# A change to a kernel

A Trainium2 kernel in raw Bass. Each change is traced through the code before it is run; then its result is given, and at the end why.

## The inputs

From the reference program:

~~~python
kernel_name = 'mk_adj_preln_d1_adj_r2_ddd8a1'
~~~

The reference program's inputs, by name, type and shape:

~~~text
x: float32 [64, 128, 128]
adj: float32 [64, 128, 128]
L0_gnn_w_se: float32 [3, 128]
L0_gnn_b_se: float32 [3]
L0_gnn_conv1_w: float32 [128, 128, 1]
L0_gnn_bn1_g: float32 [128]
L0_gnn_bn1_b: float32 [128]
L0_gnn_bn1_m: float32 [128]
L0_gnn_bn1_v: float32 [128]
L0_gnn_conv2_w: float32 [128, 128, 17]
L0_gnn_bn2_g: float32 [128]
L0_gnn_bn2_b: float32 [128]
L0_gnn_bn2_m: float32 [128]
L0_gnn_bn2_v: float32 [128]
L0_gnn_w_msg: float32 [128, 128]
L0_gnn_b_msg: float32 [128]
L0_gnn_w_ih: float32 [384, 256]
L0_gnn_b_ih: float32 [384]
L0_gnn_w_hh: float32 [384, 128]
L0_gnn_b_hh: float32 [384]
~~~

## The kernel

This version passes the check below. Parts that the changes do not touch are left out, as marked.

~~~python
from contextlib import ExitStack
import concourse.bass as bass
from concourse import mybir
F32 = mybir.dt.float32
F32R = mybir.dt.float32r
BF16 = mybir.dt.bfloat16
ALU = mybir.AluOpType
ACT = mybir.ActivationFunctionType
AX = mybir.AxisListType
EPS = 1e-5
GB = 4
QUAD = 32
def gnn_block(nc, x, adj, w_se, b_se, conv1_w, bn1_g, bn1_b, bn1_m, bn1_v, conv2_w, bn2_g, bn2_b, bn2_m, bn2_v,
              w_msg, b_msg, w_ih, b_ih, w_hh, b_hh, out):
    NB, N, D = x.shape
    NSE = w_se.shape[0]
    TAPS = conv2_w.shape[2]
    HALF = TAPS // 2
    NG = NB // GB
    GC = GB * N
# ... lines 21 to 23 left out
    UOFF = 2
    UPAD = UN + 5
    ctx = ExitStack()
    with ctx:
        def sb(name, shape, dt=F32):
            return ctx.enter_context(nc.sbuf_tensor(name, shape, dt))
        def sem(name):
            return ctx.enter_context(nc.semaphore(name))
        NVEC = 14 + NSE
        vecs = sb("vecs", [NVEC, D])
        vcol = sb("vcol", [D, NVEC])
# ... lines 35 to 38 left out
        gru_b = sb("gru_b", [D, 4])
# ... lines 40 to 42 left out
        c2_nat = sb("c2_nat", [D, D * TAPS])
        c2_sums = sb("c2_sums", [D, HALF, D])
# ... lines 45 to 51 stand in the diff
        w_lo = sb("w_lo", [D, NMAT, D], F32R)
        w_ms = sb("w_ms", [D, MS])
        ident = sb("ident", [128, 128])
# ... lines 55 to 57 left out
        x_all = sb("x_all", [N, NB, D])
        adj_in = [sb(f"adj_in{p}", [N, GB, N]) for p in range(2)]
        adj_T = sb("adj_T", [N, GC])
# ... lines 61 to 69 left out
        x_norm = sb("x_norm", [N, GB, D])
        h_f = [sb(f"h_f{p}", [D, GC]) for p in range(2)]
# ... lines 72 to 78 stand in the diff
        a1_lo = [sb(f"a1_lo{p}", [D, 3, GB, UPAD], F32R) for p in range(2)]
        ms_b = sb("ms_b", [N, GB, MS])
# ... lines 81 to 89 left out
        edge = sb("edge", [N, GC])
        edge_m = sb("edge_m", [N, GC])
        nmp_hi = [sb(f"nmp_hi{p}", [D, GC], F32R) for p in range(2)]
        nmp_lo = [sb(f"nmp_lo{p}", [D, GC], F32R) for p in range(2)]
# ... lines 94 to 98 left out
        conv_f = sb("conv_f", [D, GC])
        conv_hi = sb("conv_hi", [D, GC], F32R)
# ... lines 101 to 112 stand in the diff
        B_CA, B_CB, B_R, B_Z, B_HN, B_N, B_F0, B_F1 = range(8)
        vecs_in, msgw_in, c1_in, c2_in, gruw_in, bias_in = (sem(n) for n in (
            "vecs_in", "msgw_in", "c1_in", "c2_in", "gruw_in", "bias_in"))
        x_in = [sem(f"x_in{p}") for p in range(2)]
        adj_in_sem = [sem(f"adj_in_sem{p}") for p in range(2)]
        out_done = [sem(f"out_done{p}") for p in range(2)]
        const_set = sem("const_set")
# ... lines 120 to 126 stand in the diff
        parts_ready = sem("parts_ready")
        parts2_ready = sem("parts2_ready")
        mean_ready = sem("mean_ready")
        vareps_ready = sem("vareps_ready")
        rstd_ready = sem("rstd_ready")
        xnorm_ready = sem("xnorm_ready")
# ... lines 133 to 139 stand in the diff
        msb_ready = sem("msb_ready")
        msg_ready = sem("msg_ready")
# ... lines 142 to 145 left out
        dlT_ready, drT_ready = sem("dlT_ready"), sem("drT_ready")
        adjT_ready = sem("adjT_ready")
        dist_done = sem("dist_done")
        edge_ready, edgem_ready = sem("edge_ready"), sem("edgem_ready")
        nmp_done, nmphi_ready, nmplo_ready = sem("nmp_done"), sem("nmphi_ready"), sem("nmplo_ready")
        q0_done, q1_done, q2_done = sem("q0_done"), sem("q1_done"), sem("q2_done")
        q0_ready, q1_ready = sem("q0_ready"), sem("q1_ready")
        hq0_ready, q01_ready, hq01_ready = sem("hq0_ready"), sem("q01_ready"), sem("hq01_ready")
# ... lines 154 to 163 stand in the diff
                eng.wait_ge(s, value)
# ... lines 165 to 190 stand in the diff
        @block.sync
        def _(sp):
            def load_adj(g, p):
                for i in range(N // QUAD):
                    rows = slice(i * QUAD, (i + 1) * QUAD)
                    src = adj[bass.ds(g * GB, GB), :, rows].rearrange("b (j c) a -> c b j a", c=QUAD)
# ... lines 197 to 229 stand in the diff
            pool.memset(halves[:, :], -0.5).then_inc(const_set, 1)
            pool.wait_ge(const_set, 2)
            pool.affine_select(out=ident[:, :], in_=ident[:, :], compare_op=ALU.not_equal, fill=1.0, base=0,
                               pattern=[[-1, 128]], channel_multiplier=1).then_inc(const_set, 1)
            pool.wait_ge(const_set, 3)
            pool.tensor_copy(ident_b[:, :], ident[:, :]).then_inc(const_set, 1)
            pool.dma_start(bias_row[:, 0:D], b_msg.partition_broadcast(N)).then_inc(bias_in, 16)
            pool.dma_start(bias_row[:, D:D + NSE], b_se.partition_broadcast(N)).then_inc(bias_in, 16)
            def norm_rstd(g):
                wait(pool, vareps_ready, g + 1)
                pool.tensor_tensor(rstd[:, :], var_eps[:, :], halves[:, 0:GB], ALU.pow).then_inc(rstd_ready, 1)
            def conv_parts(g):
                h_even, h_odd = (pairs_out(h_s[:, :])[:, :, :, e] for e in range(2))
                wait(pool, hs_ready, g + 1)
                wait(pool, convf_ready, 2 * g)
                wait(pool, q0_ready, g + 1)
                pool.tensor_tensor(h_q0[:, :, :], h_even, q0[:, :, 0:N // 2], ALU.add).then_inc(hq0_ready, 1)
                wait(pool, q1_ready, g + 1)
# ... lines 248 to 278 stand in the diff
                act.activation(w_hi[:, mats[0]:mats[-1] + 1, :], bank[chunk_bank[c]][:, 0:len(mats) * D],
                               ACT.Copy).then_inc(w_hi_ready, 1)
            def h_copies(g, p):
# ... lines 282 to 284 left out
                act.activation(h_f[p][:, :], bank[B_F0][:, :], ACT.Relu).then_inc(hf_ready, 1)
                wait(act, hf_ready, g + 1)
                act.activation(h_hi[p][:, :], h_f[p][:, :], ACT.Copy).then_inc(hhi_ready, 1)
            def conv1_out(g):
# ... lines 289 to 291 left out
                act.activation(a1_f[:, :, 1:N + 1], by_graph(bank[B_F1][:, :]), ACT.Relu, bias=bn_shift[:, 0:1],
                               scale=bn_scale[:, 0:1]).then_inc(a1f_ready, 1)
            def a1_high(g, p):
                wait(act, a1f_ready, g + 1)
                wait(act, q2_done, g - 1)
                act.activation(a1_hi[p][:, 0:2, :, UOFF:UOFF + UN],
                               a1_f[:, :, :].rearrange("p b (u e) -> p e b u", e=2), ACT.Copy).then_inc(a1hi_ready, 1)
            def a1_sum_high(g, p):
                wait(act, a1sum_ready, g + 1)
                act.activation(a1_hi[p][:, 2, :, UOFF:UOFF + UN], a1_sum[:, :, :], ACT.Copy).then_inc(a1shi_ready, 1)
            def message_relu(g):
                wait(act, msb_ready, 2 * (g + 1))
                wait(act, nmp_done, g)
                act.activation(msg[:, :, :], ms_b[:, :, 0:D], ACT.Relu).then_inc(msg_ready, 1)
            def dist_right(g):
                wait(act, distT_done, g + 1)
                wait(act, dist_done, g)
                act.activation(dist_rT[:, :], bank[B_F1][:, 0:N // 2].bitcast(BF16), ACT.Copy).then_inc(drT_ready, 1)
            def edges(g):
                wait(act, dist_done, g + 1)
                wait(act, edgem_ready, g)
                act.activation(edge[:, :], bank[B_Z][:, :], ACT.Exp).then_inc(edge_ready, 1)
            def nmp_high(g, p):
                wait(act, nmp_done, g + 1)
                wait(act, gru_n_done, g - 1)
                act.activation(nmp_hi[p][:, :], bank[B_F0][:, :], ACT.Copy).then_inc(nmphi_ready, 1)
# ... lines 318 to 325 stand in the diff
                src = bank[conv_bank(p, 0)][:, 0:GB * QCOLS[0]].rearrange("p (b u) -> p b u", b=GB)
                act.activation(q0[:, :, :], src[:, :, 0:UN], ACT.Copy, scale=bn_scale[:, 1:2]).then_inc(q0_ready, 1)
            def q1_scaled(g, p):
                wait(act, q1_done, g + 1)
                wait(act, convf_ready, 2 * g)
                src = bank[conv_bank(p, 1)][:, 0:GB * QCOLS[1]].rearrange("p (b u) -> p b u", b=GB)
                act.activation(q1[:, :, :], src, ACT.Copy, scale=bn_scale[:, 1:2]).then_inc(q1_ready, 1)
            def conv_high(g):
# ... lines 334 to 400 stand in the diff
                dve.memset(t[:, :, :, 0:UOFF].bitcast(F32), 0.0).then_inc(dve_const, 1)
                dve.memset(t[:, :, :, UOFF + UN:UPAD].bitcast(F32), 0.0).then_inc(dve_const, 1)
# ... lines 403 to 410 left out
            for k, (a, b) in enumerate(PAIRS):
# ... lines 412 to 415 left out
            def x_stats(g, p):
# ... lines 417 to 440 left out
            def h_low(g, p):
                wait(dve, hhi_ready, g + 1)
                dve.tensor_tensor(h_lo[p][:, :], h_f[p][:, :], h_hi[p][:, :].bitcast(F32), ALU.subtract
                                  ).then_inc(hlo_ready, 1)
# ... lines 445 to 453 left out
            def a1_sum_low(g, p):
                wait(dve, a1shi_ready, g + 1)
                dve.tensor_tensor(a1_lo[p][:, 2, :, UOFF:UOFF + UN], a1_sum[:, :, :],
                                  a1_hi[p][:, 2, :, UOFF:UOFF + UN].bitcast(F32), ALU.subtract
                                  ).then_inc(a1slo_ready, 1)
# ... lines 459 to 499 left out
            def dist_left(g):
                wait(dve, distT_done, g + 1)
                dve.tensor_tensor(dist_lT[:, :, :], bank[B_F0][:, 0:N // 2].bitcast(BF16).unsqueeze(1).broadcast_to([128, GB, N]),
                                  quad_mask[:, :, :], ALU.mult).then_inc(dlT_ready, 1)
            def adj_transposed(g, p):
                wait(dve, adj_in_sem[p], N // QUAD * moved(g, p))
                dve.transpose(adj_T[:, :], adj_in[p][:, :, :].rearrange("n b m -> n (b m)")).then_inc(adjT_ready, 1)
            def masked_edges(g):
                wait(dve, adjT_ready, g + 1)
                wait(dve, edge_ready, g + 1)
                dve.tensor_tensor(edge_m[:, :], adj_T[:, :], edge[:, :], ALU.mult).then_inc(edgem_ready, 1)
            def nmp_low(g, p):
                wait(dve, nmphi_ready, g + 1)
                dve.tensor_tensor(nmp_lo[p][:, :], bank[B_F0][:, :], nmp_hi[p][:, :].bitcast(F32), ALU.subtract
                                  ).then_inc(nmplo_ready, 1)
            def conv_even(g):
                wait(dve, hq0_ready, g + 1)
                wait(dve, q1_ready, g + 1)
                dve.tensor_tensor(pairs_out(conv_f[:, :])[:, :, :, 0], h_q0[:, :, :], q1[:, :, :], ALU.add
                                  ).then_inc(convf_ready, 1)
            def conv_odd(g, p):
                wait(dve, hq01_ready, g + 1)
                wait(dve, q2_done, g + 1)
                src = bank[conv_bank(p, 2)][:, 0:GB * QCOLS[2]].rearrange("p (b u) -> p b u", b=GB)
                dve.scalar_tensor_tensor(pairs_out(conv_f[:, :])[:, :, :, 1], src, bn_scale[:, 1:2], h_q01[:, :, :],
                                         ALU.mult, ALU.add).then_inc(convf_ready, 1)
            def conv_low(g):
# ... lines 527 to 558 stand in the diff
                dve.tensor_tensor(w_lo[:, part, :],
                                  bank[chunk_bank[c]][:, 0:len(chunks[c]) * D].rearrange("p (m d) -> p m d", d=D),
                                  w_hi[:, part, :].bitcast(F32), ALU.subtract).then_inc(w_lo_ready, 1)
            x_stats(0, 0)
            dve.wait_ge(msgT_done, 1)
# ... lines 564 to 570 stand in the diff
            dve.tensor_copy(w_ms[:, D:D + NSE], vcol[:, 14:NVEC]).then_inc(w_ms_ready, 1)
            dve.tensor_tensor(gru_s[:, :], vcol[:, 8:10], vcol[:, 11:13], ALU.add).then_inc(bn_chain, 1)
            dve.tensor_scalar(gru_b[:, 2:3], vcol[:, 13:14], 0.5, None, ALU.mult).then_inc(bn_chain, 1)
            dve.tensor_copy(gru_b[:, 3:4], vcol[:, 10:11]).then_inc(bn_chain, 1)
            dve.wait_ge(bn_chain, 3)
            dve.tensor_scalar(gru_b[:, 0:2], gru_s[:, :], 0.5, None, ALU.mult).then_inc(bn_chain, 1)
            dve.wait_ge(bn_rstd_ready, 2)
            dve.tensor_tensor(bn_scale[:, :], vcol[:, 0:8:4], bn_rstd[:, :], ALU.mult).then_inc(bn_chain, 1)
            dve.wait_ge(bn_chain, 5)
# ... lines 580 to 644 stand in the diff
                pe.matmul(out, w_hi[:, mat, :], hi, start=start, stop=False)
                pe.matmul(out, w_hi[:, mat, :], lo, start=False, stop=False)
                last = pe.matmul(out, w_lo[:, mat, :], hi, start=False, stop=stop)
                if done is not None:
                    last.then_inc(done, 1)
            def conv2_taps(g, p, k, first, last):
# ... lines 651 to 656 left out
                dst = bank[conv_bank(p, k)][:, 0:GB * QCOLS[k]].rearrange("p (b u) -> p b u", b=GB)
# ... lines 658 to 668 left out
                for j in order[first:last]:
# ... lines 670 to 674 left out
                    cols = slice(lo + start + shift + UOFF, hi + start + shift + UOFF)
                    mat = SUMS + j if k == 2 and j < HALF else CONV2 + 2 * j + parity
# ... lines 677 to 679 left out
            def h_transposes(g):
                wait(pe, xnorm_ready, GB * (g + 1))
                wait(pe, nmplo_ready, g)
                for b in range(GB):
                    t = pe.transpose(bank[B_F0][:, b * N:(b + 1) * N], x_norm[:, b, :], ident[:, :])
                t.then_inc(hT_done, 1)
            def conv1(g, p):
                wait(pe, hhi_ready, g + 1)
                wait(pe, hlo_ready, g + 1)
                wait(pe, drT_ready, g)
                split_product(bank[B_F1][:, :], CONV1, h_hi[p][:, :], h_lo[p][:, :], True, True, conv1_done)
# ... lines 691 to 697 stand in the diff
                                      h_f[p][:, (k * half + b) * N:(k * half + b + 1) * N], w_ms[:, :],
                                      start=True, stop=True)
                    m.then_inc(msg_done, 1)
            def dist_transposes(g):
                wait(pe, dist_in_ready, DIST_OPS * (g + 1))
                wait(pe, a1f_ready, g + 1)
                pe.transpose(bank[B_F0][:, 0:N // 2].bitcast(BF16), dist_l[:, :, :].rearrange("n b k -> n (b k)"),
                             ident_b[:, :])
                pe.transpose(bank[B_F1][:, 0:N // 2].bitcast(BF16), dist_r[:, :, :].rearrange("n b k -> n (b k)"),
                             ident_b[:, :]
                             ).then_inc(distT_done, 1)
            def distances(g):
                wait(pe, dlT_ready, g + 1)
                wait(pe, drT_ready, g + 1)
                wait(pe, tz_ready, g - 1)
                for b in range(GB):
                    m = pe.matmul(bank[B_Z][:, b * N:(b + 1) * N], dist_lT[:, b, :], dist_rT[:, :],
                                  start=True, stop=True)
                m.then_inc(dist_done, 1)
            def aggregate(g):
# ... lines 718 to 720 left out
                for b in range(GB):
# ... lines 722 to 760 stand in the diff
                if earlier:
                    pe.wait_ge(w_lo_ready, earlier[-1] + 1)
# ... lines 763 to 819 stand in the diff
                conv2_taps(g, p, 1, 4, 8)
# ... lines 821 to 840 stand in the diff
def kernel(**inputs):
# ... lines 842 to 853 left out
~~~

## The check

Each version is built for the chip and then run in the instruction-level simulator with its race detector on. The run must end, and the outputs must be finite and agree with the reference within bounds. A version can fail by a data race, a semaphore race, a deadlock, NaN or inf, wrong values, a read of memory that it has not written, or a refusal by the build. The simulator fills memory that was never written with NaN and refuses most reads of bytes that still belong to an earlier tile.

## Change 1, to the kernel above

~~~diff
--- before.py
+++ after.py
@@ -45,7 +45,6 @@
         msg_nat = sb("msg_nat", [D, D])
         ih_nat = sb("ih_nat", [D, 3, 2 * D])
         hh_nat = sb("hh_nat", [D, 3, D])
-        hhn_half = sb("hhn_half", [D, D])
         CONV1, CONV2, SUMS, HH = 0, 1, 1 + TAPS, 1 + TAPS + HALF
         IH, NMAT = HH + 3, HH + 9
         w_hi = sb("w_hi", [D, NMAT, D], F32R)
@@ -72,7 +71,7 @@
         h_hi = [sb(f"h_hi{p}", [D, GC], F32R) for p in range(2)]
         h_lo = [sb(f"h_lo{p}", [D, GC], F32R) for p in range(2)]
         h_s = sb("h_s", [D, GC])
-        h_keep = sb("h_keep", [D, GC])
+        h_half = sb("h_half", [D, GC])
         a1_f = sb("a1_f", [D, GB, NPAD])
         a1_sum = sb("a1_sum", [D, GB, UN])
         a1_hi = [sb(f"a1_hi{p}", [D, 3, GB, UPAD], F32R) for p in range(2)]
@@ -101,12 +100,12 @@
         conv_lo = sb("conv_lo", [D, GC], F32R)
         t_r = sb("t_r", [D, GC])
         t_z = sb("t_z", [D, GC])
-        r2 = sb("r2", [D, GC])
+        hh_n = sb("hh_n", [D, GC])
         hn = sb("hn", [D, GC])
         n_pre = sb("n_pre", [D, GC])
         n_gate = sb("n_gate", [D, GC])
-        diff = sb("diff", [D, GC])
-        zdiff = sb("zdiff", [D, GC])
+        z_h = sb("z_h", [D, GC])
+        z_n = sb("z_n", [D, GC])
         gru = sb("gru", [D, GC])
         y = [sb(f"y{p}", [N, GB, D]) for p in range(2)]
         bank = [ctx.enter_context(nc.psum_tensor(f"bank{k}", [128, GC], F32)) for k in range(8)]
@@ -120,7 +119,7 @@
         dve_const = sem("dve_const")
         vecT_done, vcol_ready, bn_rstd_ready, bn_chain = (sem(n) for n in (
             "vecT_done", "vcol_ready", "bn_rstd_ready", "bn_chain"))
-        c2_sums_ready, hhn_ready = sem("c2_sums_ready"), sem("hhn_ready")
+        c2_sums_ready = sem("c2_sums_ready")
         msgT_done, w_ms_ready = sem("msgT_done"), sem("w_ms_ready")
         wT_done, w_hi_ready, w_lo_ready = sem("wT_done"), sem("w_hi_ready"), sem("w_lo_ready")
         stats_ready = sem("stats_ready")
@@ -133,7 +132,7 @@
         hT_done = sem("hT_done")
         hf_ready, hhi_ready, hlo_ready = sem("hf_ready"), sem("hhi_ready"), sem("hlo_ready")
         conv1_done = sem("conv1_done")
-        hs_ready, hkeep_ready = sem("hs_ready"), sem("hkeep_ready")
+        hs_ready, hhalf_ready = sem("hs_ready"), sem("hhalf_ready")
         a1f_ready, a1hi_ready, a1lo_ready = sem("a1f_ready"), sem("a1hi_ready"), sem("a1lo_ready")
         a1sum_ready, a1shi_ready, a1slo_ready = sem("a1sum_ready"), sem("a1shi_ready"), sem("a1slo_ready")
         msg_done = sem("msg_done")
@@ -154,10 +153,10 @@
         convf_ready, convhi_ready, convlo_ready = sem("convf_ready"), sem("convhi_ready"), sem("convlo_ready")
         gru_hn_done, gru_r_done, gru_z_done, gru_n_done = (sem(n) for n in (
             "gru_hn_done", "gru_r_done", "gru_z_done", "gru_n_done"))
-        tr_ready, tz_ready, r2_ready, hn_ready, npre_ready = (sem(n) for n in (
-            "tr_ready", "tz_ready", "r2_ready", "hn_ready", "npre_ready"))
-        ngate_ready, diff_ready, zdiff_ready, gru_ready = (sem(n) for n in (
-            "ngate_ready", "diff_ready", "zdiff_ready", "gru_ready"))
+        tr_ready, tz_ready, hhn_ready, hn_ready, npre_ready = (sem(n) for n in (
+            "tr_ready", "tz_ready", "hhn_ready", "hn_ready", "npre_ready"))
+        zh_ready, ngate_ready, zn_ready, gru_ready = (sem(n) for n in (
+            "zh_ready", "ngate_ready", "zn_ready", "gru_ready"))
         outT_done, y_ready = sem("outT_done"), sem("y_ready")
         def wait(eng, s, value):
             if not (isinstance(value, int) and value <= 0):
@@ -165,26 +164,31 @@
         def moved(g, p):
             return 8 * g + 16 - 8 * p
         def groups(eng, iteration):
-            iteration(0, 0, True, False)
-            iteration(1, 1, False, False)
+            iteration(1, 1, False)
             with eng.Fori(1, NG // 2 - 1) as pair:
-                iteration(2 * pair, 0, False, False)
-                iteration(2 * pair + 1, 1, False, False)
-            iteration(NG - 2, 0, False, False)
-            iteration(NG - 1, 1, False, True)
+                iteration(2 * pair, 0, False)
+                iteration(2 * pair + 1, 1, False)
+            iteration(NG - 2, 0, False)
+            iteration(NG - 1, 1, True)
+        def column_parts(last):
+            if not last:
+                return [(0, slice(0, GC))]
+            return [(k, slice(k * GC // 2, (k + 1) * GC // 2)) for k in range(2)]
         def by_graph(ap):
             return ap.rearrange("p (b n) -> p b n", b=GB)
         def pairs_out(ap):
             return ap.rearrange("p (b u e) -> p b u e", b=GB, e=2)
         chunks = [[CONV1]] + [list(range(k, min(k + GB, NMAT))) for k in range(CONV2, NMAT, GB)]
-        EARLY = sum(c[0] < HH for c in chunks)
-        chunk_bank = [(B_CA, B_CB, B_N)[c % 3] if c < EARLY else B_N for c in range(len(chunks))]
+        chunk_bank = [(B_R, B_CB, B_N)[c % 3] for c in range(len(chunks))]
+        TAP_CHUNKS = sum(c[0] < SUMS for c in chunks)
+        SUM_CHUNKS = sum(c[0] < HH for c in chunks)
         PAIRS = [(a, b) for a in range(3) for b in range(3 - a)]
         EMB = NSE + 1
         ONE_SLOT = len(PAIRS) * EMB
         DIST_OPS = 3 + 3 + 1
         DVE_CONSTS = 2 * 4 + 1 + 2 + 1 + 2 + 3 + GB
         QCOLS = (UN + 1, N // 2, N // 2)
+        R_BANKS, Z_BANKS, N_BANKS, LAST_OUT_BANKS = (B_R, B_F0), (B_Z, B_F1), (B_N, B_CA), (B_HN, B_CB)
         def conv_bank(p, k):
             return (B_CA, B_CB)[(p + k) % 2]
         block = ctx.enter_context(nc.Block())
@@ -197,33 +201,36 @@
                     sp.dma_start(adj_in[p][rows, :, :].rearrange("c b (j a) -> c b j a", a=QUAD), src
                                  ).then_inc(adj_in_sem[p], 16)
             sp.dma_start(x_all[:, 0:GB, :], x[0:GB].rearrange("b n d -> n b d")).then_inc(x_in[0], 16)
+            sp.dma_start(msg_nat[:, :], w_msg).then_inc(msgw_in, 16)
             sp.dma_start(c1_nat[:, :], conv1_w.rearrange("o i k -> o (i k)")).then_inc(c1_in, 16)
-            for row, src in enumerate((bn1_g, bn1_b, bn1_m, bn1_v, bn2_g, bn2_b, bn2_m, bn2_v)):
+            for row, src in enumerate((bn1_g, bn1_b, bn1_m, bn1_v, bn2_g, bn2_b)):
                 sp.dma_start(vecs[row:row + 1, :], src.rearrange("(a d) -> a d", a=1)).then_inc(vecs_in, 16)
-            sp.dma_start(vecs[8:11, :], b_ih.rearrange("(a d) -> a d", a=3)).then_inc(vecs_in, 16)
-            sp.dma_start(vecs[11:14, :], b_hh.rearrange("(a d) -> a d", a=3)).then_inc(vecs_in, 16)
-            sp.dma_start(vecs[14:NVEC, :], w_se).then_inc(vecs_in, 16)
+            sp.dma_start(x_all[:, GB:2 * GB, :], x[GB:2 * GB].rearrange("b n d -> n b d")).then_inc(x_in[1], 16)
+            load_adj(0, 0)
+            sp.dma_start(hh_nat[:, :, :], w_hh.rearrange("(a o) i -> o a i", a=3)).then_inc(gruw_in, 16)
+            sp.dma_start(ih_nat[:, :, :], w_ih.rearrange("(a o) i -> o a i", a=3)).then_inc(gruw_in, 16)
+            load_adj(1, 1)
+            def load_ahead(g, p):
+                wait(sp, x_in[p], moved(g, p))
+                sp.dma_start(x_all[:, bass.ds((g + 2) * GB, GB), :],
+                             x[bass.ds((g + 2) * GB, GB)].rearrange("b n d -> n b d")).then_inc(x_in[p], 16)
+                wait(sp, adjT_ready, g + 1)
+                load_adj(g + 2, p)
+            def iteration(g, p, last):
+                if not (isinstance(g, int) and g + 2 >= NG):
+                    load_ahead(g, p)
+                wait(sp, y_ready, g)
+                sp.dma_start(out[bass.ds((g - 1) * GB, GB)].rearrange("b n d -> n b d"), y[1 - p][:, :, :]
+                             ).then_inc(out_done[1 - p], 16)
+            load_ahead(0, 0)
+            groups(sp, iteration)
+            for k, cols in column_parts(True):
+                sp.wait_ge(y_ready, NG + k)
+                graphs = slice(cols.start // N, cols.stop // N)
+                sp.dma_start(out[(NG - 1) * GB + graphs.start:(NG - 1) * GB + graphs.stop].rearrange("b n d -> n b d"),
+                             y[(NG - 1) % 2][:, graphs, :]).then_inc(out_done[(NG - 1) % 2], 16)
             for p in range(2):
-                load_adj(p, p)
-            sp.dma_start(x_all[:, GB:2 * GB, :], x[GB:2 * GB].rearrange("b n d -> n b d")).then_inc(x_in[1], 16)
-            def iteration(g, p, first, last):
-                if not (isinstance(g, int) and g + 2 >= NG):
-                    wait(sp, x_in[p], moved(g, p))
-                    sp.dma_start(x_all[:, bass.ds((g + 2) * GB, GB), :],
-                                 x[bass.ds((g + 2) * GB, GB)].rearrange("b n d -> n b d")).then_inc(x_in[p], 16)
-                if not (isinstance(g, int) and g + 2 >= NG):
-                    wait(sp, adjT_ready, g + 1)
-                    load_adj(g + 2, p)
-                if not first:
-                    wait(sp, y_ready, g)
-                    sp.dma_start(out[bass.ds((g - 1) * GB, GB)].rearrange("b n d -> n b d"), y[1 - p][:, :, :]
-                                 ).then_inc(out_done[1 - p], 16)
-            groups(sp, iteration)
-            sp.wait_ge(y_ready, NG)
-            sp.dma_start(out[(NG - 1) * GB:NG * GB].rearrange("b n d -> n b d"), y[(NG - 1) % 2][:, :, :]
-                         ).then_inc(out_done[(NG - 1) % 2], 16)
-            for p in range(2):
-                sp.wait_ge(out_done[p], 16 * (NG // 2))
+                sp.wait_ge(out_done[p], 16 * (NG // 2 + p))
         @block.gpsimd
         def _(pool):
             pool.memset(ident[:, :], 0.0).then_inc(const_set, 1)
@@ -248,31 +255,35 @@
                 pool.tensor_tensor(q01[:, :, :], q0[:, :, 1:UN], q1[:, :, :], ALU.add).then_inc(q01_ready, 1)
                 wait(pool, q01_ready, g + 1)
                 pool.tensor_tensor(h_q01[:, :, :], h_odd, q01[:, :, :], ALU.subtract).then_inc(hq01_ready, 1)
-            norm_rstd(0)
-            pool.dma_start(hh_nat[:, :, :], w_hh.rearrange("(a o) i -> o a i", a=3)).then_inc(gruw_in, 16)
-            pool.dma_start(ih_nat[:, :, :], w_ih.rearrange("(a o) i -> o a i", a=3)).then_inc(gruw_in, 16)
+            taps_nat = c2_nat[:, :].rearrange("o (i k) -> o k i", k=TAPS)
             def tap_sums(half):
                 js = slice(half * HALF // 2, (half + 1) * HALF // 2)
                 pool.tensor_tensor(c2_sums[:, js, :], taps_nat[:, 0:TAPS - 1:2, :][:, js, :],
                                    taps_nat[:, 1:TAPS:2, :][:, js, :], ALU.add).then_inc(c2_sums_ready, 1)
-            taps_nat = c2_nat[:, :].rearrange("o (i k) -> o k i", k=TAPS)
-            pool.wait_ge(c2_in, 16)
-            tap_sums(0)
+            norm_rstd(0)
             pool.wait_ge(vcol_ready, 1)
             pool.tensor_scalar(bn_rstd[:, :], vcol[:, 3:8:4], EPS, None, ALU.add).then_inc(bn_rstd_ready, 1)
             pool.wait_ge(bn_rstd_ready, 1)
             pool.tensor_tensor(bn_rstd[:, :], bn_rstd[:, :], halves[:, 0:2], ALU.pow).then_inc(bn_rstd_ready, 1)
+            norm_rstd(1)
+            pool.wait_ge(c2_in, 16)
+            tap_sums(0)
             tap_sums(1)
-            norm_rstd(1)
-            def iteration(g, p, first, last):
+            conv_parts(0)
+            norm_rstd(2)
+            def iteration(g, p, last):
                 conv_parts(g)
                 if not (isinstance(g, int) and g + 2 >= NG):
                     norm_rstd(g + 2)
             groups(pool, iteration)
         @block.scalar
         def _(act):
-            act.dma_start(msg_nat[:, :], w_msg).then_inc(msgw_in, 16)
             act.dma_start(c2_nat[:, :], conv2_w.rearrange("o i k -> o (i k)")).then_inc(c2_in, 16)
+            for row, src in ((6, bn2_m), (7, bn2_v)):
+                act.dma_start(vecs[row:row + 1, :], src.rearrange("(a d) -> a d", a=1)).then_inc(vecs_in, 16)
+            act.dma_start(vecs[8:11, :], b_ih.rearrange("(a d) -> a d", a=3)).then_inc(vecs_in, 16)
+            act.dma_start(vecs[11:14, :], b_hh.rearrange("(a d) -> a d", a=3)).then_inc(vecs_in, 16)
+            act.dma_start(vecs[14:NVEC, :], w_se).then_inc(vecs_in, 16)
             def weights_high(c):
                 mats = chunks[c]
                 act.wait_ge(wT_done, c + 1)
@@ -318,8 +329,8 @@
             def h_shifted(g, p):
                 wait(act, hq01_ready, g)
                 act.activation(h_s[:, :], h_f[p][:, :], ACT.Identity, bias=bn_shift[:, 1:2]).then_inc(hs_ready, 1)
-                wait(act, diff_ready, g)
-                act.activation(h_keep[:, :], h_f[p][:, :], ACT.Copy).then_inc(hkeep_ready, 1)
+                wait(act, zh_ready, g)
+                act.activation(h_half[:, :], h_f[p][:, :], ACT.Copy, scale=0.5).then_inc(hhalf_ready, 1)
             def q0_scaled(g, p):
                 wait(act, q0_done, g + 1)
                 wait(act, hq01_ready, g)
@@ -334,67 +345,88 @@
                 wait(act, convf_ready, 2 * (g + 1))
                 wait(act, gru_n_done, g)
                 act.activation(conv_hi[:, :], conv_f[:, :], ACT.Relu).then_inc(convhi_ready, 1)
-            def gates_rz(g):
-                wait(act, gru_r_done, g + 1)
-                wait(act, r2_ready, g)
-                act.activation(t_r[:, :], bank[B_R][:, :], ACT.Tanh, bias=gru_b[:, 0:1], scale=0.5).then_inc(tr_ready, 1)
-                wait(act, gru_z_done, g + 1)
-                wait(act, zdiff_ready, g)
-                act.activation(t_z[:, :], bank[B_Z][:, :], ACT.Tanh, bias=gru_b[:, 1:2], scale=0.5).then_inc(tz_ready, 1)
-            def gate_n(g):
-                wait(act, npre_ready, g + 1)
+            def hh_n_half(g):
+                wait(act, gru_hn_done, g + 1)
+                wait(act, hn_ready, g)
+                act.activation(hh_n[:, :], bank[B_HN][:, :], ACT.Identity, bias=gru_b[:, 2:3], scale=0.5
+                               ).then_inc(hhn_ready, 1)
+            def gate_r(g, k, cols):
+                wait(act, gru_r_done, g + 1 + k)
+                wait(act, hn_ready, g)
+                act.activation(t_r[:, cols], bank[R_BANKS[k]][:, cols], ACT.Tanh, bias=gru_b[:, 0:1], scale=0.5
+                               ).then_inc(tr_ready, 1)
+            def gate_z(g, k, cols):
+                wait(act, gru_z_done, g + 1 + k)
+                wait(act, zn_ready, g)
+                act.activation(t_z[:, cols], bank[Z_BANKS[k]][:, cols], ACT.Tanh, bias=gru_b[:, 1:2], scale=0.5
+                               ).then_inc(tz_ready, 1)
+            def gate_n(g, k, cols):
+                wait(act, npre_ready, g + 1 + k)
                 wait(act, gru_ready, g)
-                act.activation(n_gate[:, :], n_pre[:, :], ACT.Tanh, bias=gru_b[:, 3:4]).then_inc(ngate_ready, 1)
+                act.activation(n_gate[:, cols], n_pre[:, cols], ACT.Tanh, bias=gru_b[:, 3:4]).then_inc(ngate_ready, 1)
             weights_high(0)
+            h_copies(0, 0)
             weights_high(1)
-            h_copies(0, 0)
             weights_high(2)
             act.wait_ge(bn_chain, 7)
             act.wait_ge(dve_const, DVE_CONSTS)
             conv1_out(0)
+            a1_high(0, 0)
+            weights_high(3)
+            weights_high(4)
             message_relu(0)
-            weights_high(3)
-            a1_high(0, 0)
             dist_right(0)
-            weights_high(4)
-            edges(0)
             a1_sum_high(0, 0)
             weights_high(5)
+            edges(0)
             weights_high(6)
-            for c in range(7, EARLY):
-                weights_high(c)
+            q0_scaled(0, 0)
             nmp_high(0, 0)
-            def iteration(g, p, first, last):
+            weights_high(7)
+            h_copies(1, 1)
+            weights_high(8)
+            h_shifted(0, 0)
+            q1_scaled(0, 0)
+            conv1_out(1)
+            a1_high(1, 1)
+            weights_high(9)
+            message_relu(1)
+            dist_right(1)
+            a1_sum_high(1, 1)
+            edges(1)
+            conv_high(0)
+            nmp_high(1, 1)
+            hh_n_half(0)
+            def iteration(g, p, last):
                 q = 1 - p
-                if not first:
-                    gates_rz(g - 1)
+                gate_r(g - 1, 0, slice(0, GC))
+                gate_z(g - 1, 0, slice(0, GC))
                 if not last:
                     h_copies(g + 1, q)
-                if not first:
-                    gate_n(g - 1)
+                gate_n(g - 1, 0, slice(0, GC))
                 if not last:
                     conv1_out(g + 1)
-                if first:
-                    weights_high(EARLY)
-                if not last:
                     a1_high(g + 1, q)
                     message_relu(g + 1)
                     dist_right(g + 1)
                 q0_scaled(g, p)
                 if not last:
                     edges(g + 1)
-                if first:
-                    weights_high(EARLY + 1)
                 h_shifted(g, p)
                 q1_scaled(g, p)
                 if not last:
                     a1_sum_high(g + 1, q)
-                if not last:
                     nmp_high(g + 1, q)
                 conv_high(g)
+                hh_n_half(g)
             groups(act, iteration)
-            gates_rz(NG - 1)
-            gate_n(NG - 1)
+            first_half, second_half = column_parts(True)
+            gate_r(NG - 1, *first_half)
+            gate_z(NG - 1, *first_half)
+            gate_r(NG - 1, *second_half)
+            gate_n(NG - 1, *first_half)
+            gate_z(NG - 1, *second_half)
+            gate_n(NG - 1, *second_half)
         @block.vector
         def _(dve):
             for t in a1_hi + a1_lo:
@@ -527,32 +559,33 @@
                 wait(dve, convhi_ready, g + 1)
                 dve.scalar_tensor_tensor(conv_lo[:, :], conv_f[:, :], 0.0, conv_hi[:, :].bitcast(F32),
                                          ALU.max, ALU.subtract).then_inc(convlo_ready, 1)
-            def gate_pre(g):
-                wait(dve, tr_ready, g + 1)
-                dve.tensor_scalar(r2[:, :], t_r[:, :], 1.0, None, ALU.add).then_inc(r2_ready, 1)
-                wait(dve, gru_hn_done, g + 1)
-                wait(dve, r2_ready, g + 1)
-                dve.scalar_tensor_tensor(hn[:, :], bank[B_HN][:, :], gru_b[:, 2:3], r2[:, :], ALU.add, ALU.mult
+            def gate_pre(g, k, cols):
+                wait(dve, tr_ready, g + 1 + k)
+                wait(dve, hhn_ready, g + 1)
+                dve.scalar_tensor_tensor(hn[:, cols], t_r[:, cols], 1.0, hh_n[:, cols], ALU.add, ALU.mult
                                          ).then_inc(hn_ready, 1)
-                wait(dve, gru_n_done, g + 1)
-                wait(dve, hn_ready, g + 1)
-                dve.tensor_tensor(n_pre[:, :], bank[B_N][:, :], hn[:, :], ALU.add).then_inc(npre_ready, 1)
-            def gate_out(g):
-                wait(dve, ngate_ready, g + 1)
-                wait(dve, hkeep_ready, g + 1)
-                dve.tensor_tensor(diff[:, :], h_keep[:, :], n_gate[:, :], ALU.subtract).then_inc(diff_ready, 1)
-                wait(dve, tz_ready, g + 1)
-                wait(dve, diff_ready, g + 1)
-                dve.scalar_tensor_tensor(zdiff[:, :], t_z[:, :], 1.0, diff[:, :], ALU.add, ALU.mult
-                                         ).then_inc(zdiff_ready, 1)
-                wait(dve, zdiff_ready, g + 1)
-                dve.scalar_tensor_tensor(gru[:, :], zdiff[:, :], 0.5, n_gate[:, :], ALU.mult, ALU.add
+                wait(dve, gru_n_done, g + 1 + k)
+                wait(dve, hn_ready, g + 1 + k)
+                dve.tensor_tensor(n_pre[:, cols], bank[N_BANKS[k]][:, cols], hn[:, cols], ALU.add).then_inc(npre_ready, 1)
+                wait(dve, tz_ready, g + 1 + k)
+                wait(dve, hhalf_ready, g + 1)
+                dve.scalar_tensor_tensor(z_h[:, cols], t_z[:, cols], 1.0, h_half[:, cols], ALU.add, ALU.mult
+                                         ).then_inc(zh_ready, 1)
+            def gate_out(g, k, cols):
+                wait(dve, ngate_ready, g + 1 + k)
+                dve.scalar_tensor_tensor(z_n[:, cols], t_z[:, cols], 1.0, n_gate[:, cols], ALU.subtract, ALU.mult
+                                         ).then_inc(zn_ready, 1)
+                wait(dve, zh_ready, g + 1 + k)
+                wait(dve, zn_ready, g + 1 + k)
+                dve.scalar_tensor_tensor(gru[:, cols], z_n[:, cols], -0.5, z_h[:, cols], ALU.mult, ALU.add
                                          ).then_inc(gru_ready, 1)
-            def result(g, p):
-                wait(dve, outT_done, g + 1)
+            def result(g, p, k, cols, src):
+                graphs = slice(cols.start // N, cols.stop // N)
+                wait(dve, outT_done, g + 1 + k)
                 wait(dve, out_done[p], moved(g, p) - 16)
-                dve.tensor_tensor(y[p][:, :, :], by_graph(bank[B_N][:, :]), x_all[:, bass.ds(g * GB, GB), :],
-                                  ALU.add).then_inc(y_ready, 1)
+                dve.tensor_tensor(y[p][:, graphs, :], bank[src][:, cols].rearrange("p (b d) -> p b d", d=D),
+                                  x_all[:, bass.ds(g * GB + graphs.start, graphs.stop - graphs.start), :], ALU.add
+                                  ).then_inc(y_ready, 1)
             def weights_low(c):
                 part = slice(chunks[c][0], chunks[c][-1] + 1)
                 dve.wait_ge(w_hi_ready, c + 1)
@@ -564,7 +597,6 @@
             dve.tensor_copy(w_ms[:, 0:D], bank[B_F1][:, D:2 * D]).then_inc(w_ms_ready, 1)
             weights_low(0)
             x_normed(0)
-            weights_low(1)
             dve.wait_ge(vecT_done, 1)
             dve.tensor_copy(vcol[:, :], bank[B_F1][:, 0:NVEC]).then_inc(vcol_ready, 1)
             dve.wait_ge(vcol_ready, 1)
@@ -580,65 +612,77 @@
             dve.tensor_tensor(bn_ms[:, :], vcol[:, 2:8:4], bn_scale[:, :], ALU.mult).then_inc(bn_chain, 1)
             dve.wait_ge(bn_chain, 6)
             dve.tensor_tensor(bn_shift[:, :], vcol[:, 1:8:4], bn_ms[:, :], ALU.subtract).then_inc(bn_chain, 1)
-            dve.wait_ge(gruw_in, 32)
-            dve.tensor_scalar(hhn_half[:, :], hh_nat[:, 2, :], 0.5, None, ALU.mult).then_inc(hhn_ready, 1)
             h_low(0, 0)
+            weights_low(1)
             weights_low(2)
             dve.wait_ge(bias_in, 32)
             dve.wait_ge(dve_const, DVE_CONSTS)
             messages(0)
-            dist_sides(0)
-            dist_left(0)
             a1_low(0, 0)
             weights_low(3)
             weights_low(4)
+            dist_sides(0)
+            x_stats(1, 1)
+            a1_sum_low(0, 0)
+            weights_low(5)
+            dist_left(0)
             adj_transposed(0, 0)
             masked_edges(0)
-            a1_sum_low(0, 0)
-            weights_low(5)
             weights_low(6)
-            for c in range(7, EARLY):
-                weights_low(c)
-            x_stats(1, 1)
+            x_normed(1)
             nmp_low(0, 0)
-            x_normed(1)
-            def iteration(g, p, first, last):
+            weights_low(7)
+            h_low(1, 1)
+            weights_low(8)
+            messages(1)
+            dist_sides(1)
+            conv_even(0)
+            a1_low(1, 1)
+            weights_low(9)
+            dist_left(1)
+            adj_transposed(1, 1)
+            masked_edges(1)
+            conv_odd(0, 0)
+            conv_low(0)
+            a1_sum_low(1, 1)
+            x_stats(2, 0)
+            nmp_low(1, 1)
+            x_normed(2)
+            def iteration(g, p, last):
                 q = 1 - p
                 before_last_two = not (isinstance(g, int) and g + 2 >= NG)
-                if not first:
-                    gate_pre(g - 1)
+                gate_pre(g - 1, 0, slice(0, GC))
                 if not last:
                     h_low(g + 1, q)
                     messages(g + 1)
                     dist_sides(g + 1)
-                if first:
-                    weights_low(EARLY)
-                if not first:
-                    gate_out(g - 1)
+                gate_out(g - 1, 0, slice(0, GC))
                 if not last:
                     dist_left(g + 1)
                     a1_low(g + 1, q)
                     adj_transposed(g + 1, q)
                     masked_edges(g + 1)
-                if first:
-                    weights_low(EARLY + 1)
                 if before_last_two:
                     x_stats(g + 2, p)
                 conv_even(g)
                 if not last:
                     a1_sum_low(g + 1, q)
                 conv_odd(g, p)
-                if not first:
-                    result(g - 1, q)
+                result(g - 1, q, 0, slice(0, GC), B_N)
                 conv_low(g)
                 if not last:
                     nmp_low(g + 1, q)
                 if before_last_two:
                     x_normed(g + 2)
             groups(dve, iteration)
-            gate_pre(NG - 1)
-            gate_out(NG - 1)
-            result(NG - 1, (NG - 1) % 2)
+            first_half, second_half = column_parts(True)
+            last = (NG - 1, (NG - 1) % 2)
+            gate_pre(NG - 1, *first_half)
+            gate_pre(NG - 1, *second_half)
+            gate_out(NG - 1, *first_half)
+            gate_out(NG - 1, *second_half)
+            result(*last, *first_half, LAST_OUT_BANKS[0])
+            result(*last, *second_half, LAST_OUT_BANKS[1])
         @block.tensor
         def _(pe):
             def split_product(out, mat, hi, lo, start, stop, done=None):
@@ -691,7 +735,7 @@
             def messages(g, p):
                 half = GB // 2
                 wait(pe, hf_ready, g + 1)
-                wait(pe, hn_ready, g - 1)
+                wait(pe, hhn_ready, g - 1)
                 for k, dst in enumerate((B_HN, B_F0)):
                     for b in range(half):
                         m = pe.matmul(bank[dst][:, b * MS:(b + 1) * MS],
@@ -722,39 +766,48 @@
                     m = pe.matmul(bank[B_F0][:, b * N:(b + 1) * N], msg[:, b, :], edge_m[:, b * N:(b + 1) * N],
                                   start=True, stop=True)
                 m.then_inc(nmp_done, 1)
-            def gru_products(g, p, first, last):
+            def gru_part(banks, mat, act, start, stop, parts, done=None):
+                for k, cols in parts:
+                    split_product(bank[banks[k]][:, cols], mat, act[0][:, cols], act[1][:, cols], start, stop, done)
+            def gru_products(g, p, last, between=None):
                 h, nmp, conv = (h_hi[p], h_lo[p]), (nmp_hi[p], nmp_lo[p]), (conv_hi, conv_lo)
-                def part(dst, mat, act, start, stop, done=None):
-                    split_product(bank[dst][:, :], mat, act[0][:, :], act[1][:, :], start, stop, done)
+                parts = column_parts(last)
+                if not last:
+                    wait(pe, msb_ready, 2 * (g + 2))
+                else:
+                    wait(pe, hhn_ready, g)
+                gru_part((B_HN,), HH + 2, h, True, True, column_parts(False), gru_hn_done)
+                wait(pe, tr_ready, g)
+                wait(pe, nmplo_ready, g + 1)
+                gru_part(R_BANKS, HH, h, True, False, parts)
+                gru_part(R_BANKS, IH + 1, nmp, False, False, parts)
+                if between is not None:
+                    between()
+                if not last:
+                    wait(pe, edge_ready, g + 2)
+                else:
+                    wait(pe, tz_ready, g)
+                    wait(pe, drT_ready, g + 1)
+                gru_part(Z_BANKS, HH + 1, h, True, False, parts)
+                gru_part(Z_BANKS, IH + 3, nmp, False, False, parts)
+                wait(pe, y_ready, g)
                 if last:
-                    wait(pe, hn_ready, g)
-                    wait(pe, tr_ready, g)
-                    wait(pe, tz_ready, g)
-                else:
-                    wait(pe, msb_ready, 2 * (g + 2))
-                    wait(pe, tr_ready, g)
-                    wait(pe, edge_ready, g + 2)
-                wait(pe, nmplo_ready, g + 1)
-                part(B_HN, HH + 2, h, True, True, gru_hn_done)
-                part(B_R, HH, h, True, False)
-                part(B_R, IH + 1, nmp, False, False)
-                part(B_Z, HH + 1, h, True, False)
-                part(B_Z, IH + 3, nmp, False, False)
-                wait(pe, y_ready, g)
-                part(B_N, IH + 5, nmp, True, False)
+                    wait(pe, q1_ready, g + 1)
+                gru_part(N_BANKS, IH + 5, nmp, True, False, parts)
                 wait(pe, convhi_ready, g + 1)
                 wait(pe, convlo_ready, g + 1)
-                part(B_R, IH, conv, False, True, gru_r_done)
-                part(B_Z, IH + 2, conv, False, True, gru_z_done)
-                part(B_N, IH + 4, conv, False, True, gru_n_done)
-            def out_transposes(g):
-                wait(pe, gru_ready, g + 1)
-                for b in range(GB):
-                    t = pe.transpose(bank[B_N][:, b * N:(b + 1) * N], gru[:, b * N:(b + 1) * N], ident[:, :])
+                for part in parts:
+                    gru_part(R_BANKS, IH, conv, False, True, [part], gru_r_done)
+                    gru_part(Z_BANKS, IH + 2, conv, False, True, [part], gru_z_done)
+                    gru_part(N_BANKS, IH + 4, conv, False, True, [part], gru_n_done)
+            def out_transposes(g, k, cols, dst):
+                wait(pe, gru_ready, g + 1 + k)
+                for b in range(cols.start // N, cols.stop // N):
+                    t = pe.transpose(bank[dst][:, b * N:(b + 1) * N], gru[:, b * N:(b + 1) * N], ident[:, :])
                 t.then_inc(outT_done, 1)
             c2_taps = c2_nat[:, :].rearrange("o (i k) -> o k i", k=TAPS)
             natural = [c1_nat[:, :]] + [c2_taps[:, k, :] for k in range(TAPS)] + [c2_sums[:, j, :] for j in range(HALF)]
-            natural += [hh_nat[:, 0, :], hh_nat[:, 1, :], hhn_half[:, :]]
+            natural += [hh_nat[:, gate, :] for gate in range(3)]
             natural += [ih_nat[:, gate, half * D:(half + 1) * D] for gate in range(3) for half in range(2)]
             def weight_transposes(c):
                 earlier = [e for e in range(c) if chunk_bank[e] == chunk_bank[c]]
@@ -763,57 +816,67 @@
                 for k, m in enumerate(chunks[c]):
                     t = pe.transpose(bank[chunk_bank[c]][:, k * D:(k + 1) * D], natural[m], ident[:, :])
                 t.then_inc(wT_done, 1)
+            def split_done(count):
+                pe.wait_ge(w_hi_ready, count)
+                pe.wait_ge(w_lo_ready, count)
             pe.wait_ge(const_set, 4)
             pe.wait_ge(msgw_in, 16)
             pe.transpose(bank[B_F1][:, D:2 * D], msg_nat[:, :], ident[:, :]).then_inc(msgT_done, 1)
             pe.wait_ge(c1_in, 16)
             weight_transposes(0)
-            pe.wait_ge(c2_in, 16)
-            weight_transposes(1)
-            h_transposes(0)
             pe.wait_ge(w_ms_ready, 1)
             pe.wait_ge(vecs_in, 16 * 11)
             pe.transpose(bank[B_F1][:, 0:NVEC], vecs[:, :], ident[0:NVEC, 0:NVEC]).then_inc(vecT_done, 1)
-            weight_transposes(2)
+            h_transposes(0)
+            pe.wait_ge(c2_in, 16)
+            weight_transposes(1)
             pe.wait_ge(w_ms_ready, 2)
             messages(0, 0)
-            pe.wait_ge(w_hi_ready, 1)
-            pe.wait_ge(w_lo_ready, 1)
+            weight_transposes(2)
+            split_done(1)
             conv1(0, 0)
             weight_transposes(3)
+            weight_transposes(4)
             dist_transposes(0)
-            weight_transposes(4)
-            distances(0)
+            split_done(TAP_CHUNKS - 1)
+            conv2_taps(0, 0, 0, 0, 4)
             pe.wait_ge(c2_sums_ready, 2)
             weight_transposes(5)
+            distances(0)
+            conv2_taps(0, 0, 0, 4, 8)
             weight_transposes(6)
-            pe.wait_ge(hhn_ready, 1)
+            split_done(TAP_CHUNKS)
+            conv2_taps(0, 0, 0, 8, 9)
             pe.wait_ge(gruw_in, 32)
-            for c in range(7, EARLY):
-                weight_transposes(c)
+            weight_transposes(7)
             aggregate(0)
-            pe.wait_ge(w_hi_ready, EARLY - 1)
-            pe.wait_ge(w_lo_ready, EARLY - 1)
-            def iteration(g, p, first, last):
+            split_done(SUM_CHUNKS)
+            conv2_taps(0, 0, 1, 0, 4)
+            h_transposes(1)
+            weight_transposes(8)
+            conv2_taps(0, 0, 1, 4, 8)
+            messages(1, 1)
+            conv2_taps(0, 0, 2, 0, 2)
+            conv1(1, 1)
+            weight_transposes(9)
+            conv2_taps(0, 0, 2, 2, 4)
+            dist_transposes(1)
+            conv2_taps(0, 0, 2, 4, 8)
+            distances(1)
+            conv2_taps(0, 0, 2, 8, 9)
+            split_done(len(chunks))
+            gru_products(0, 0, False, between=lambda: aggregate(1))
+            def iteration(g, p, last):
                 q = 1 - p
-                if first:
-                    conv2_taps(g, p, 0, 0, 4)
+                if not last:
                     h_transposes(g + 1)
-                else:
-                    if not last:
-                        h_transposes(g + 1)
-                    conv2_taps(g, p, 0, 0, 4)
+                conv2_taps(g, p, 0, 0, 4)
                 if not last:
                     messages(g + 1, q)
                 conv2_taps(g, p, 0, 4, 6)
                 if not last:
                     conv1(g + 1, q)
-                if first:
-                    weight_transposes(EARLY)
                 conv2_taps(g, p, 0, 6, 9)
-                if first:
-                    pe.wait_ge(w_hi_ready, EARLY)
-                    pe.wait_ge(w_lo_ready, EARLY)
                 conv2_taps(g, p, 1, 0, 4)
                 if not last:
                     dist_transposes(g + 1)
@@ -821,20 +884,17 @@
                 conv2_taps(g, p, 2, 0, 1)
                 if not last:
                     distances(g + 1)
-                if first:
-                    weight_transposes(EARLY + 1)
                 conv2_taps(g, p, 2, 1, 5)
-                if not first:
-                    out_transposes(g - 1)
+                out_transposes(g - 1, 0, slice(0, GC), B_N)
                 if not last:
                     aggregate(g + 1)
                 conv2_taps(g, p, 2, 5, 9)
-                if first:
-                    pe.wait_ge(w_hi_ready, len(chunks))
-                    pe.wait_ge(w_lo_ready, len(chunks))
-                gru_products(g, p, first, last)
+                gru_products(g, p, last)
             groups(pe, iteration)
-            out_transposes(NG - 1)
+            pe.wait_ge(hhn_ready, NG)
+            pe.wait_ge(convf_ready, 2 * NG)
+            for (k, cols), dst in zip(column_parts(True), LAST_OUT_BANKS):
+                out_transposes(NG - 1, k, cols, dst)
 INPUTS = ["x", "adj"] + ["L0_gnn_" + n for n in (
     "w_se", "b_se", "conv1_w", "bn1_g", "bn1_b", "bn1_m", "bn1_v", "conv2_w", "bn2_g", "bn2_b", "bn2_m", "bn2_v",
     "w_msg", "b_msg", "w_ih", "b_ih", "w_hh", "b_hh")]
~~~

### Trace

1. Hunks in order.
 - Buffers: `hhn_half`, `h_keep`, `r2`, `diff`, `zdiff` go; `h_half`, `hh_n`, `z_h`, `z_n` come, with semaphores to match.
 - `groups` starts at group 1; `column_parts` splits the last group in two; `chunk_bank` becomes (B_R, B_CB, B_N); last-group bank pairs are named.
 - SP: loads reordered, `load_ahead`, a two-part final store.
 - Pool and ACT: preambles run group 0 and the front of group 1; five `vecs` loads move to ACT.
 - DVE: the gate formula is rewritten and takes columns.
 - PE: weight chunks interleave with group 0; `gru_products` is reordered; the tail is split.

2. Constants. Taps `0..9`, `0..8`, `0..9` for k = 0, 1, 2 imply TAPS=17, HALF=8. So SUMS=18, HH=26, IH=29, NMAT=35. Chunks are [0], 1-4, 5-8, 9-12, 13-16, 17-20, 21-24, 25-28, 29-32, 33-34, which is ten, matching `weights_high(0..9)`, `weights_low(0..9)` and `weight_transposes(0..9)`. TAP_CHUNKS=6, SUM_CHUNKS=8.

3. Are weights split before use? `split_done(5)` covers matrices 0-16 and `split_done(6)` adds 17, the last tap. Taps (0, 0..8) run before the second of these, so tap 16 must be last in `order`. That line is left out; the separate `8, 9` call is consistent with it. Sums 18-25 end in chunk 7, covered by `split_done(SUM_CHUNKS)`. `split_done(len(chunks))` precedes the GRU.

4. Chunk banks are R, CB, N repeating. Reuse waits on `w_lo_ready, earlier[-1] + 1`; `weights_low` waits `w_hi_ready`, so both readers are finished. Conv k=1 of group 0 writes CB after count 8, hence after chunk 7 (CB) is read. The GRU writes R and N after count 10, hence after chunks 9 and 8.

5. Loads. `vecs_in` gets 6 from SP and 2+1+1+1 from ACT: 11, and PE waits `16 * 11`. The Trainium skill's DMA page says only a full count proves landing when DMAs share a semaphore; 11 is the full total. `gruw_in` 32 is likewise all of its DMAs. Rows 6 and 7 are still bn2 mean and variance.

6. Does the preamble deadlock?
 - Pool `norm_rstd(1)` stands before the tap sums and needs `x_stats(1, 1)`, which DVE reaches after `weights_low(4)` and `dist_sides(0)`. PE issues chunk 4 earlier and needs `c2_sums_ready` 2 only at chunk 5.
 - ACT `weights_high(5)` follows `a1_sum_high(0, 0)`, which needs the DVE sum, not chunk 5. DVE `dist_left(0)` follows `weights_low(5)`; PE places chunk 5 before `distances(0)`.
 - `split_done(8)` needs ACT past `q0_scaled(0)` and `nmp_high(0)`; PE has issued tap 8 and `aggregate(0)` by then. DVE `x_normed(1)` needs only Pool's second rstd.
 - `distances(1)` needs `dist_left(1)` behind `weights_low(9)`; chunk 9 is issued before `dist_transposes(1)`. `conv_even(0)` needs k=1 taps, already issued.
 - `nmp_low(1, 1)` needs `aggregate(1)`, which is the `between` callback. The first GRU part ahead of it waits msb 4, tr 0 and nmplo 1, all reachable. No cycle.

7. SP. `load_ahead(0, 0)` issues x group 2 before waiting adjT 1, so preamble `x_stats(2, 0)` is fed. `load_ahead(1, 1)` waits adjT 2, which the DVE preamble supplies. Then y_ready 1 stores group 0.

8. Preamble PSUM reuse. F0: `h_transposes(1)` waits nmplo 1, which follows `nmp_high(0)`. `messages(1, 1)` overwrites HN with hhn 0 as its wait, so is DVE's read of `messages(0)` ordered? It also waits `hf_ready` 2, behind hT 2 and nmplo 1, which DVE issues after that read in its strict FIFO. F1: `conv1(1, 1)` waits drT 1. Z: the GRU waits edge 2. Closed.

9. Formula. hh_n = 0.5·HN + 0.5·b; (t_r+1)·hh_n equals r(HN+b). z_h = (t_z+1)·h/2; z_n = (t_z−1)·n; −0.5·z_n + z_h = (1−z)n + zh. The unhalved `hh_nat[:, gate, :]` fits the new scale. The operands are SBUF or PSUM on ACT and DVE; none goes to Pool.

10. Overwrites, middle group g. `hh_n` and `t_r` wait `hn_ready, g`. `h_half` waits `zh_ready, g`. `t_z` waits `zn_ready, g`; does that cover z_h's read too? ACT waited zh g earlier in `h_shifted(g)`, so yes. `n_gate` waits `gru_ready, g`. `n_pre` is rewritten after DVE waited ngate. `gru` is rewritten after `result(g-1)` waited outT g. `edge_m` is rewritten after `nmp_low(g)`, which follows the aggregate.

11. Middle PSUM. HN: `messages(g+1)` waits hhn g, and the GRU product then waits msb 2(g+2). R waits tr g. Z: distances wait tz g, and the GRU waits edge g+2. N waits y g. ACT's `hh_n_half(g)` at the end of an iteration needs only the first GRU product. Removing the early nmplo wait leaves it before the first nmp product.

12. Last group, p=1, G=NG−1. HN waits hhn G. R uses R and F0, after tr G and nmplo NG. Z uses Z and F1, after tz G and drT NG; edges of G precede nmplo NG. N uses N and CA: conv_bank(1, 1) is CA, and q1 NG closes its reader. Each half starts its group in its own bank, so `first_mm` of one half cannot clear the other's bits.

13. Tail. ACT order is r0, z0, r1, n0, z1, n1. n0 needs npre NG, from r0, z0 and n products of half 0. DVE's second `gate_pre` needs z1, which follows n0 and does not wait for that half. No cycle. `out_transposes` uses HN after hhn NG and CB after convf 2NG; conv_bank(1, 2) is CB, read by `conv_odd`. `result` reads the same pair and columns.

14. Stores. `y_ready` NG and NG+1 gate the two halves. `out_done[1]` ends at 16(NG/2+1), which the final wait names for p=1. The second half's `out_done` threshold is already met at the first half.

15. Left-out waits in `h_copies`, `conv2_taps` and `aggregate` are unchanged and use no removed name; they are not judged.

16. Nothing fails on the printed lines. The riskiest new access is the last group's write of CA by the N product, closed by `wait(pe, q1_ready, g + 1)`. The remaining risk lies in the hidden tap order and waits. The forecast is a pass.

Verdict before the run: it passes the check (chance of passing: 82 in 100).

### Result

The version passed the check.

## Why change 1 passed

A near version failed with a data race:

~~~text
PsumBankConflict: PSUM bank conflict (core 0): Activation READ(bank2) and the earlier PE WRITE(bank2) both use PSUM bank 2, partitions 0-31, and nothing orders them: the earlier instruction is PE instruction #2114 and engine Activation is only synchronized with PE instructions through #2107.
Prior Instruction I-2468 :  PE Matmult out=[dt.float32@bank2_set+256:[[512, 128], [1, 256]]] in=[dt.float32r@conv_hi_set+256:[[512, 128], [1, 256]], dt.float32r@w_hi_set+3712:[[4480, 128], [1, 128]]] start_tensor_calc=False stop_tensor_calc=False tile_size=(128, 128) tile_position=(0, 0) 
[cut]
~~~

From that version to this one (the hunks that bear on the fault; 2 others are left out):

~~~diff
--- before.py
+++ after.py
@@ -189,5 +189,5 @@
         DVE_CONSTS = 2 * 4 + 1 + 2 + 1 + 2 + 3 + GB
         QCOLS = (UN + 1, N // 2, N // 2)
-        LAST_OUT_BANKS = (B_F0, B_F1)
+        R_BANKS, Z_BANKS, N_BANKS, LAST_OUT_BANKS = (B_R, B_F0), (B_Z, B_F1), (B_N, B_CA), (B_HN, B_CB)
         def conv_bank(p, k):
             return (B_CA, B_CB)[(p + k) % 2]
@@ -354,10 +354,10 @@
                 wait(act, gru_r_done, g + 1 + k)
                 wait(act, hn_ready, g)
-                act.activation(t_r[:, cols], bank[B_R][:, cols], ACT.Tanh, bias=gru_b[:, 0:1], scale=0.5
+                act.activation(t_r[:, cols], bank[R_BANKS[k]][:, cols], ACT.Tanh, bias=gru_b[:, 0:1], scale=0.5
                                ).then_inc(tr_ready, 1)
             def gate_z(g, k, cols):
                 wait(act, gru_z_done, g + 1 + k)
                 wait(act, zn_ready, g)
-                act.activation(t_z[:, cols], bank[B_Z][:, cols], ACT.Tanh, bias=gru_b[:, 1:2], scale=0.5
+                act.activation(t_z[:, cols], bank[Z_BANKS[k]][:, cols], ACT.Tanh, bias=gru_b[:, 1:2], scale=0.5
                                ).then_inc(tz_ready, 1)
             def gate_n(g, k, cols):
@@ -567,5 +567,5 @@
                 wait(dve, gru_n_done, g + 1 + k)
                 wait(dve, hn_ready, g + 1 + k)
-                dve.tensor_tensor(n_pre[:, cols], bank[B_N][:, cols], hn[:, cols], ALU.add).then_inc(npre_ready, 1)
+                dve.tensor_tensor(n_pre[:, cols], bank[N_BANKS[k]][:, cols], hn[:, cols], ALU.add).then_inc(npre_ready, 1)
                 wait(dve, tz_ready, g + 1 + k)
                 wait(dve, hhalf_ready, g + 1)
@@ -767,31 +767,38 @@
                                   start=True, stop=True)
                 m.then_inc(nmp_done, 1)
-            def gru_part(dst, mat, act, start, stop, done=None, cols=slice(0, GC)):
-                split_product(bank[dst][:, cols], mat, act[0][:, cols], act[1][:, cols], start, stop, done)
-            def gru_hn_r(g, p, last):
+            def gru_part(banks, mat, act, start, stop, parts, done=None):
+                for k, cols in parts:
+                    split_product(bank[banks[k]][:, cols], mat, act[0][:, cols], act[1][:, cols], start, stop, done)
+            def gru_products(g, p, last, between=None):
+                h, nmp, conv = (h_hi[p], h_lo[p]), (nmp_hi[p], nmp_lo[p]), (conv_hi, conv_lo)
+                parts = column_parts(last)
                 if not last:
                     wait(pe, msb_ready, 2 * (g + 2))
                 else:
                     wait(pe, hhn_ready, g)
-                gru_part(B_HN, HH + 2, (h_hi[p], h_lo[p]), True, True, gru_hn_done)
+                gru_part((B_HN,), HH + 2, h, True, True, column_parts(False), gru_hn_done)
                 wait(pe, tr_ready, g)
-                gru_part(B_R, HH, (h_hi[p], h_lo[p]), True, False)
                 wait(pe, nmplo_ready, g + 1)
-                gru_part(B_R, IH + 1, (nmp_hi[p], nmp_lo[p]), False, False)
-            def gru_z_n(g, p, last):
+                gru_part(R_BANKS, HH, h, True, False, parts)
+                gru_part(R_BANKS, IH + 1, nmp, False, False, parts)
+                if between is not None:
+                    between()
                 if not last:
                     wait(pe, edge_ready, g + 2)
                 else:
                     wait(pe, tz_ready, g)
-                gru_part(B_Z, HH + 1, (h_hi[p], h_lo[p]), True, False)
-                gru_part(B_Z, IH + 3, (nmp_hi[p], nmp_lo[p]), False, False)
+                    wait(pe, drT_ready, g + 1)
+                gru_part(Z_BANKS, HH + 1, h, True, False, parts)
+                gru_part(Z_BANKS, IH + 3, nmp, False, False, parts)
                 wait(pe, y_ready, g)
-                gru_part(B_N, IH + 5, (nmp_hi[p], nmp_lo[p]), True, False)
+                if last:
+                    wait(pe, q1_ready, g + 1)
+                gru_part(N_BANKS, IH + 5, nmp, True, False, parts)
                 wait(pe, convhi_ready, g + 1)
                 wait(pe, convlo_ready, g + 1)
-                for _, cols in column_parts(last):
-                    gru_part(B_R, IH, (conv_hi, conv_lo), False, True, gru_r_done, cols)
-                    gru_part(B_Z, IH + 2, (conv_hi, conv_lo), False, True, gru_z_done, cols)
-                    gru_part(B_N, IH + 4, (conv_hi, conv_lo), False, True, gru_n_done, cols)
+                for part in parts:
+                    gru_part(R_BANKS, IH, conv, False, True, [part], gru_r_done)
+                    gru_part(Z_BANKS, IH + 2, conv, False, True, [part], gru_z_done)
+                    gru_part(N_BANKS, IH + 4, conv, False, True, [part], gru_n_done)
             def out_transposes(g, k, cols, dst):
                 wait(pe, gru_ready, g + 1 + k)
~~~

The riskiest place is the last group's tail, where the GRU products run in column halves and `gate_r` or `gate_z` reads one half while PE still writes the other.

In the near version both halves went to the same bank: `gate_r` read `bank[B_R][:, cols]` while PE's later `gru_part(B_R, IH, ..., cols)` wrote columns from 256 on. The message names that pattern: a PE write at bank 2 offset 256 from `conv_hi_set+256`, an Activation read of bank 2, and Activation synchronised with PE only through #2107 while the write is #2114. Bank 2 is B_R in `range(8)`. `gru_r_done` for the first half says nothing of the second half's products, and disjoint columns do not help: the Trainium skill's PSUM page says two engines in one bank and quadrant collide whatever the columns.

Here `R_BANKS, Z_BANKS, N_BANKS, LAST_OUT_BANKS = (B_R, B_F0), (B_Z, B_F1), (B_N, B_CA), (B_HN, B_CB)` gives each half its own bank. The borrowed banks are freed by `wait(pe, nmplo_ready, g + 1)` (F0), `wait(pe, drT_ready, g + 1)` (F1), `wait(pe, q1_ready, g + 1)` (CA), and before the out transposes `hhn_ready, NG` and `convf_ready, 2 * NG`.

On a chip. No chip run of this version is shown, and a pass in the simulator leaves that open.

The trace in hindsight. The forecast was right. Step 12 decided it: separate banks per half, each with the wait that frees it. Its reason for separate banks, that `first_mm` of one half cannot clear the other's bits, is true but is not the fault the near run showed; that was an ACT read against a PE write in one bank. Step 12 did not name that collision.

One clause of step 13 is too strong: it lists z0 among the sources of npre NG, but `gate_pre` increments `npre_ready` before `wait(dve, tz_ready, g + 1 + k)`, so n0 needs r0 and the n product and not z0; its conclusion that there is no cycle stands. 

Step 3 rested on the left-out `order`, and step 15 set aside hidden waits in `h_copies`, `conv2_taps` and `aggregate`; the pass settles these doubts for the simulator only.

To carry over. When a PSUM result is split into column parts so that one engine reads a part while TensorE still writes the next, check that the parts lie in different banks, and that each borrowed bank's last reader is waited for.
